# A change to a kernel

A Trainium2 kernel in Tile for eight cores. Each change is traced through the code before it is run; then its result is given, and at the end why.

## The inputs

From the reference program:

~~~python
kernel_name = 'mk_adaln_d1_jaxref_r8_cb290e'
_drawn_inputs = setup_float32
def setup_float32(seed: int=0):
    np.random.seed(seed)
    _w = jnp.asarray
    def _L0_attn_setup():
        import jax, jax.numpy as jnp
        import numpy as np
        B, T, DM = (1, 1024, 128)
        DS, DC, EXP = (16, 4, 2)
        DI = DM * EXP
        key = jax.random.key(0)
        ks = jax.random.split(key, 6)
        sc = lambda k, shape, s: jax.random.normal(k, shape, jnp.float32) * s
        return {'x': jax.random.normal(ks[0], (B, T, DM), jnp.float32), 'W_in': sc(ks[1], (DM, 2 * DI), 0.02), 'conv_w': sc(ks[2], (DI, 1, DC), 0.2), 'conv_b': jnp.zeros((DI,), jnp.float32), 'W_x': sc(ks[3], (DI, 2 * DS + 1), 0.02), 'A_log': jnp.log(jnp.arange(1, DS + 1, dtype=jnp.float32)), 'D': jnp.ones((DI,), jnp.float32), 'W_out': sc(ks[4], (DI, DM), 0.02)}
    _L0_attn_in = _L0_attn_setup()
    def _L0_ffn_setup():
        import jax, jax.numpy as jnp
        import numpy as np
        B, S, D = (4, 256, 128)
        E = 8
        TOPK = 2
        I = 938
        def _swiglu(x, gate_up, down):
            h = jnp.einsum('bsd,fd->bsf', x, gate_up)
            g, u = jnp.split(h, 2, axis=-1)
            return jnp.einsum('bsi,di->bsd', jax.nn.silu(g) * u, down)
        key = jax.random.key(0)
        ks = jax.random.split(key, 6)
        scale = 1.0 / np.sqrt(D)
        return {'hidden_states': jax.random.normal(ks[0], (B, S, D), dtype=jnp.float32), 'gate_weight': jax.random.normal(ks[1], (E, D), dtype=jnp.float32) * scale, 'shared_gate_up': jax.random.normal(ks[2], (2 * I, D), dtype=jnp.float32) * scale, 'shared_down': jax.random.normal(ks[3], (D, I), dtype=jnp.float32) * (1.0 / np.sqrt(I)), 'experts_gate_up': jax.random.normal(ks[4], (E, 2 * I, D), dtype=jnp.float32) * scale, 'experts_down': jax.random.normal(ks[5], (E, D, I), dtype=jnp.float32) * (1.0 / np.sqrt(I))}
    _L0_ffn_in = _L0_ffn_setup()
    _L0_c = _w((lambda *s: np.random.randn(*s).astype(np.float32) * 0.05)(16, 128))
    _L0_wmod = _w((lambda *s: np.random.randn(*s).astype(np.float32) * 0.05)(128, 6 * 128) * 128 ** (-0.5))
    _d = {'L0_attn_x': _L0_attn_in['x'], 'L0_attn_W_in': _L0_attn_in['W_in'], 'L0_attn_conv_w': _L0_attn_in['conv_w'], 'L0_attn_conv_b': _L0_attn_in['conv_b'], 'L0_attn_W_x': _L0_attn_in['W_x'], 'L0_attn_A_log': _L0_attn_in['A_log'], 'L0_attn_D': _L0_attn_in['D'], 'L0_attn_W_out': _L0_attn_in['W_out'], 'L0_ffn_gate_weight': _L0_ffn_in['gate_weight'], 'L0_ffn_shared_gate_up': _L0_ffn_in['shared_gate_up'], 'L0_ffn_shared_down': _L0_ffn_in['shared_down'], 'L0_ffn_experts_gate_up': _L0_ffn_in['experts_gate_up'], 'L0_ffn_experts_down': _L0_ffn_in['experts_down'], 'L0_c': _L0_c, 'L0_wmod': _L0_wmod}
    _x0 = _d['L0_attn_x']
    _d['L0_attn_x'] = jax.random.normal(jax.random.fold_in(jax.random.key(0), 1), (16, 256, 128), dtype=_x0.dtype)
    del _x0
    return _d
def setup_float32(seed=0):
    import zlib
    import numpy as np
    out = dict(_drawn_inputs(seed))
    spreads = {'L0_attn_conv_b': (0.0, 0.1), 'L0_attn_D': (1.0, 0.2)}
    factors = {}
    for name, (base, spread) in spreads.items():
        noise = np.random.default_rng([zlib.crc32(name.encode()), seed]).standard_normal(out[name].shape)
        drawn = base * np.exp(spread * noise) if base else spread * noise
        out[name] = jnp.asarray(drawn.astype(out[name].dtype))
    for name, factor in factors.items():
        out[name] = (out[name] * factor).astype(out[name].dtype)
    return out
def setup_inputs():
    return {k: jnp.asarray(v).astype(jnp.bfloat16) for k, v in setup_float32(0).items()}
~~~

## The kernel

This version passes the check below. Parts that the changes do not touch are left out, as marked.

~~~python
import ml_dtypes
import numpy as np
import concourse.bass as bass
from concourse import mybir
BF = mybir.dt.bfloat16
F32 = mybir.dt.float32
I32 = mybir.dt.int32
ALU = mybir.AluOpType
AF = mybir.ActivationFunctionType
GROUPS = [list(range(8))]
I = 938
NT = 4
EPS = 1e-5
CAP = 96
def input_shard_spec():
    r = ("core_a", "core_b", "hbm")
    return {"L0_attn_x": (r, None, None), "L0_c": (r, None)}
def _consts():
    r = np.arange(128)[:, None]
    t = np.arange(128)[None, :]
    t2 = np.arange(256)[None, :]
    p = np.arange(128)[None, :]
# ... lines 23 to 43 left out
    off, cols, at = {}, [], 0
# ... lines 45 to 50 left out
def kernel(tc, ins, outs):
# ... lines 52 to 56 left out
    CT = cn.shape[1]
    PE, DVE, ACT, POOL, SP = nc.tensor, nc.vector, nc.scalar, nc.gpsimd, nc.sync
    with tc.sbuf_pool(name="w", bufs=1) as wp, tc.sbuf_pool(name="t", bufs=2) as tp, tc.psum_pool(name="ps", bufs=1) as pp:
        def ps(shape, dt, name, tag="b", bufs=6):
            return pp.tile(shape, dt, name=name, tag=tag, bufs=bufs)
        MAN = {mybir.EngineType.PE, mybir.EngineType.DVE, mybir.EngineType.Activation, mybir.EngineType.Pool}
        x_sb = wp.tile([128, 2, 2, 128], BF, name="x_sb")
        cst = wp.tile([128, CT], BF, name="cst")
        crow = wp.tile([2, 128], BF, name="crow")
        rows = wp.tile([13, 128], BF, name="rows")
        sgr = wp.tile([4, 128], BF, name="sgr")
        tails = wp.tile([128, 9, 128], BF, name="tails")
        w_in = wp.tile([128, 512], BF, name="w_in")
        cw = wp.tile([128, 256, 4], BF, name="cw")
        wmod = wp.tile([128, 768], BF, name="wmod")
        w_x = wp.tile([128, 2, 33], BF, name="w_x")
        w_out = wp.tile([128, 2, 128], BF, name="w_out")
# ... lines 74 to 90 left out
        def K(name):
            a, b = off[name]
            return cst[:, a:b]
        guT = wp.tile([128, 8 * 2 * I], BF, name="guT")
        sguT = wp.tile([128, 2 * I], BF, name="sguT")
        dnT = wp.tile([128, 8, 1024], BF, name="dnT")
        sdnT = wp.tile([128, 8, 128], BF, name="sdnT")
# ... lines 98 to 113 left out
        with tc.manual_schedule(engines=MAN):
            zero = wp.tile([128, 512], BF, name="zero")
            DVE.memset(zero[:], 0.0)
            epst = wp.tile([128, 1], F32, name="epst")
            DVE.memset(epst[:], EPS)
            hT = wp.tile([128, 2, 259], BF, name="hT")
            POOL.memset(hT[:, :, 0:3], 0.0)
            halfneg = wp.tile([128, 2], F32, name="halfneg")
            POOL.memset(halfneg[:], -0.5)
            POOL.memset(tails[:, :, 0:86], 0.0)
            pw = pp.tile([128, 512], F32, name="pw", tag="pw", bufs=1)
            def warm(n, cols=512):
                for _ in range(n):
                    PE.matmul(out=pw[:, 0:cols], lhsT=zero[:, 0:128], rhs=zero[:, 0:cols], start=True, stop=True)
            warm(7)
            pr = ps([128, 2], BF, "pr")
            PE.transpose(out=pr[:], in_=crow[:], identity=ident[0:2, 0:2])
            warm(2)
            mv1 = wp.tile([128, NT, 2], F32, name="mv1")
            def stats(srcs, mv, i0):
                sts = []
                for t in srcs:
                    st = tp.tile([128, 6], F32, name="st", bufs=4)
                    DVE.bn_stats(out=st[:], in_=t)
                    sts.append(st)
                for j, st in enumerate(sts):
                    DVE.bn_aggr(out=mv[:, i0 + j, :], in_=st[:])
            rs1 = wp.tile([128, NT], F32, name="rs1")
            ex = wp.tile([128, 2], F32, name="ex")
            sc = wp.tile([128, 2], BF, name="sc")
            wk = wp.tile([128, 4, 256], BF, name="wk")
            xn = wp.tile([128, NT, 128], BF, name="xn")
            pt = [ps([128, 2, 128], BF, f"pt{s}") for s in range(2)]
            for k in range(3):
                POOL.tensor_tensor(out=wk[:, k, :], in0=w_in[:, 0:256], in1=cw[:, :, k], op=ALU.mult)
            zw = wp.tile([128, 256], BF, name="zw")
            POOL.tensor_scalar(out=zw[:], in0=w_in[:, 256:512], scalar1=0.5, scalar2=None, op0=ALU.mult)
            def rstd1(s):
                sl = slice(2 * s, 2 * s + 2)
                ACT.activation(out=rs1[:, sl], in_=mv1[:, sl, 1], func=AF.Ln, bias=epst[:])
                ACT.activation(out=rs1[:, sl], in_=rs1[:, sl], func=AF.Exp, scale=-0.5)
            def norm1(i):
                DVE.tensor_scalar(out=xn[:, i, :], in0=x_sb[:, i // 2, i % 2, :], scalar1=mv1[:, i, 0:1], scalar2=rs1[:, i:i + 1], op0=ALU.subtract, op1=ALU.mult)
                PE.transpose(out=pt[i // 2][:, i % 2, :], in_=xn[:, i, :], identity=ident)
            stats([x_sb[:, 0, i, :] for i in range(2)], mv1, 0)
            rstd1(0)
            stats([x_sb[:, 1, i, :] for i in range(2)], mv1, 2)
            rstd1(1)
            ACT.activation(out=ex[:], in_=pr[:], func=AF.Exp, scale=-1.0)
            ACT.preload_act_table_set("silu_and_others")
            norm1(0)
            norm1(1)
            DVE.tensor_scalar(out=ex[:], in0=ex[:], scalar1=1.0, scalar2=None, op0=ALU.add)
            DVE.reciprocal(out=ex[:], in_=ex[:])
            DVE.tensor_tensor(out=sc[:], in0=ex[:], in1=pr[:], op=ALU.mult)
            pm = ps([128, 4, 2], F32, "pm")
            for k, c0 in enumerate((0, 128, 384, 512)):
                PE.matmul(out=pm[:, k, :], lhsT=wmod[:, c0:c0 + 128], rhs=sc[:], start=True, stop=True)
            norm1(2)
            norm1(3)
            sa = wp.tile([128, 4, 2], F32, name="sa")
            DVE.tensor_copy(out=sa[:, 0::2, :], in_=pm[:, 0::2, :])
            DVE.tensor_scalar(out=sa[:, 1::2, :], in0=pm[:, 1::2, :], scalar1=1.0, scalar2=None, op0=ALU.add)
            gB = wp.tile([128, 2, 2, 128], F32, name="gB")
            wo = wp.tile([128, 2, 2, 128], BF, name="wo")
            graw = wp.tile([128, 2, 2, 128], F32, name="graw")
            sg = wp.tile([128, 2, 2, 128], F32, name="sg")
            pbs = []
            for s in range(2):
                pbs.append(ps([128, 512], F32, "pb"))
                PE.matmul(out=pbs[s][:], lhsT=sc[:, s:s + 1].broadcast_to([128, 128]), rhs=wmod[:, 256:768], start=True, stop=True)
            def gate_sign(eng, gi):
                gr, gs = graw[:, gi, :, :], sg[:, gi, :, :]
                eng.tensor_scalar(out=gs, in0=gr, scalar1=0.0, scalar2=2.0, op0=ALU.is_ge, op1=ALU.mult)
                eng.tensor_scalar(out=gs, in0=gs, scalar1=-1.0, scalar2=None, op0=ALU.add)
                eng.tensor_tensor(out=gr, in0=gr, in1=gs, op=ALU.mult)
            def gate_floor(eng, gi):
                gr, gs = graw[:, gi, :, :], sg[:, gi, :, :]
                eng.tensor_scalar(out=gr, in0=gr, scalar1=0.25, scalar2=None, op0=ALU.max)
                eng.tensor_tensor(out=gB[:, gi, :, :], in0=gr, in1=gs, op=ALU.mult)
            DVE.tensor_scalar(out=hT[:, 0, 3:259].rearrange("d (p a) -> d p a", a=2), in0=pt[0][:].rearrange("d a p -> d p a"), scalar1=sa[:, 1, 0:1], scalar2=sa[:, 0, 0:1], op0=ALU.mult, op1=ALU.add)
            DVE.tensor_tensor(out=wk[:, 3, :], in0=w_in[:, 0:256], in1=cw[:, :, 3], op=ALU.mult)
            ACT.activation(out=hT[:, 1, 3:259].rearrange("d (p a) -> d p a", a=2), in_=pt[1][:].rearrange("d a p -> d p a"), func=AF.Identity, scale=sa[:, 1, 1:2], bias=sa[:, 0, 1:2])
            for gi, c0 in ((0, 0), (1, 384)):
                for s in range(2):
                    ACT.copy(out=graw[:, gi, s, :], in_=pbs[s][:, c0:c0 + 128])
            pr2 = ps([128, 13], BF, "pr2")
            PE.transpose(out=pr2[:], in_=rows[:], identity=ident[0:13, 0:13])
            nA = wp.tile([128, 1], F32, name="nA")
            colv = wp.tile([128, 13], F32, name="colv")
            gwT = wp.tile([128, 8], BF, name="gwT")
            DVE.tensor_copy(out=colv[:], in_=pr2[:, 0:13])
            DVE.tensor_copy(out=gwT[:], in_=pr2[:, 0:8])
            cvb, dvec = colv[:, 8:10], colv[:, 10:12]
            xsT = wp.tile([128, 2, 2, 256], BF, name="xsT")
            szT = [wp.tile([128, 2, 256], BF, name=f"szT{s}") for s in range(2)]
            wbc = wp.tile([128, 2, 2, 8, 16], BF, name="wbc")
            for b in range(2):
                for h in range(2):
                    DVE.tensor_copy(out=wbc[:, h, b, :, :], in_=w_x[:, h, 1 + 16 * b:17 + 16 * b].unsqueeze(1).broadcast_to([128, 8, 16]))
            BCr = [wp.tile([128, 2, 256], BF, name=f"BCr{s}") for s in range(2)]
            pbcs = []
            def conv(s):
                for h in range(2):
                    pc = ps([128, 256], F32, "pc")
                    for k in range(4):
                        PE.matmul(out=pc[:], lhsT=wk[:, k, h * 128:(h + 1) * 128], rhs=hT[:, s, k:k + 256], start=(k == 0), stop=(k == 3))
                    ACT.activation(out=xsT[:, s, h, :], in_=pc[:], func=AF.Silu, bias=cvb[:, h:h + 1])
            def delta(s):
                for a in range(2):
                    i = 2 * s + a
                    for h in range(2):
                        PE.matmul(out=pd[:, i:i + 1], lhsT=xsT[:, s, h, a * 128:(a + 1) * 128], rhs=w_x[:, h, 0:1], start=(h == 0), stop=(h == 1))
            def bc(s):
                pbc = ps([128, 2, 256], F32, f"pbc{s}")
                for b in range(2):
                    for h in range(2):
                        PE.matmul(out=pbc[:, b, :], lhsT=wbc[:, h, b, :, :].rearrange("p a b -> p (a b)"), rhs=xsT[:, s, h, :], start=(h == 0), stop=(h == 1))
                pbcs.append(pbc)
            conv(0)
            conv(1)
            pd = ps([128, NT], F32, "pd")
            bc(0)
            delta(0)
            delta(1)
            bc(1)
            ACT.preload_act_table_set("natural_log_exp_and_others")
            dgD = wp.tile([128, 2, 128], BF, name="dgD")
            for h in range(2):
                DVE.tensor_scalar(out=dgD[:, h, :], in0=ident, scalar1=dvec[:, h:h + 1], scalar2=None, op0=ALU.mult)
            gate_sign(DVE, 0)
            gate_floor(DVE, 0)
            gate_sign(POOL, 1)
            dmin = wp.tile([128, NT], F32, name="dmin")
            DVE.tensor_scalar(out=dmin[:], in0=pd[:], scalar1=30.0, scalar2=None, op0=ALU.min)
            ACT.activation(out=dmin[:], in_=dmin[:], func=AF.Exp)
            ACT.activation(out=dmin[:], in_=dmin[:], func=AF.Ln, bias=1.0)
            ACT.activation(out=nA[:], in_=colv[:, 12:13], func=AF.Exp)
            DVE.tensor_scalar(out=nA[:], in0=nA[:], scalar1=-1.0, scalar2=None, op0=ALU.mult)
            ACT.preload_act_table_set("exp_and_others")
            BC = {(l, s): wp.tile([128, 2, 256], BF, name=f"BC{l}{s}") for l in range(3) for s in range(2)}
            DVE.tensor_copy(out=BCr[0][:], in_=pbcs[0][:])
            pxt = ps([128, NT, 256], BF, "pxt", "a1", 1)
            for i in range(NT):
                for h in range(2):
                    PE.transpose(out=pxt[:, i, h * 128:(h + 1) * 128], in_=xsT[:, i // 2, h, (i % 2) * 128:(i % 2) * 128 + 128], identity=ident)
            warm(2)
            def masked(eng, s, l, b, key):
                eng.tensor_tensor(out=BC[l, s][:, b, :], in0=BCr[s][:, b, :], in1=K(key), op=ALU.mult)
            dl = wp.tile([128, NT], F32, name="dl")
            dlb = wp.tile([128, NT], BF, name="dlb")
            DVE.tensor_tensor(out=dl[:], in0=dmin[:], in1=pd[:], op=ALU.max)
            DVE.tensor_copy(out=dlb[:], in_=dl[:])
            masked(POOL, 0, 2, 1, "c3")
            masked(POOL, 0, 1, 0, "b2")
            LL = wp.tile([128, NT, 256], BF, name="LL")
            l2a = off["l2"][0]
            xsd = wp.tile([128, NT, 256], BF, name="xsd")
            for i in range(2):
                DVE.tensor_scalar(out=LL[:, i, :], in0=cst[:, l2a:l2a + 256], scalar1=dl[:, i:i + 1], scalar2=None, op0=ALU.mult)
            for i in range(2, 4):
                POOL.tensor_tensor(out=LL[:, i, :], in0=cst[:, l2a:l2a + 256], in1=dlb[:, i:i + 1].broadcast_to([128, 256]), op=ALU.mult)
            def gate_w(s):
                POOL.tensor_tensor(out=wo[:, s, :, :], in0=w_out[:], in1=gB[:, 0, s, :].unsqueeze(1).broadcast_to([128, 2, 128]), op=ALU.mult)
            def dB(i):
                return dlb[:, i:i + 1].broadcast_to([128, 128])
            l1 = K("l1")
            pR = ps([128, 2], F32, "pR")
# ... lines 282 to 284 left out
            R1 = wp.tile([128, 2], F32, name="R1")
            DVE.tensor_copy(out=R1[:], in_=pR[:])
            v = {(l, s): wp.tile([128, 256], F32, name=f"v{l}{s}") for l in range(3) for s in range(2)}
            E = {(l, s): wp.tile([128, 256], BF, name=f"E{l}{s}") for l in range(3) for s in range(2)}
            BCS = {(l, s): wp.tile([128, 2, 256], BF, name=f"BCS{l}{s}") for l in range(3) for s in range(2)}
            pv, p12, p3, py, po = {}, {}, {}, {}, {}
            MT = [wp.tile([128, 384], BF, name=f"MT{s}") for s in range(2)]
            t3 = [wp.tile([128, 2, 128], F32, name=f"t3{s}") for s in range(2)]
            yT = [wp.tile([128, 2, 256], BF, name=f"yT{s}") for s in range(2)]
            tz = wp.tile([128, 512], F32, name="tz")
            def cums(s, l):
                if l == 0:
                    pv[0, s] = ps([128, 256], F32, "pv1")
                    PE.matmul(out=pv[0, s][:], lhsT=dB(2 * s), rhs=K("u"), start=True, stop=False)
                    PE.matmul(out=pv[0, s][:, 128:256], lhsT=dB(2 * s + 1), rhs=K("u")[:, 0:128], start=False, stop=True)
                    return
                pv[l, s] = ps([128, 2, 128], F32, f"pv{l + 1}")
                for a in range(2):
                    i = 2 * s + a
                    PE.matmul(out=pv[l, s][:, a, :], lhsT=dB(i), rhs=K(f"m{l + 1}a"), start=True, stop=False)
                    PE.matmul(out=pv[l, s][:, a, :], lhsT=LL[:, i, (l - 1) * 128:l * 128], rhs=K(f"m{l + 1}b"), start=False, stop=True)
            def v0(s):
                DVE.scalar_tensor_tensor(out=v[0, s][:], in0=pv[0, s][:], scalar=R1[:, s:s + 1], in1=K("s1"), op0=ALU.subtract, op1=ALU.mult)
            def absv(l, s):
                ACT.activation(out=v[l, s][:], in_=pv[l, s][:].rearrange("p i b -> p (i b)"), func=AF.Abs)
            def expo(l, s):
                ACT.activation(out=E[l, s][:], in_=v[l, s][:], func=AF.Exp, scale=nA[:])
            def scaled(l, s):
                if l < 2:
                    DVE.tensor_tensor(out=BCS[l, s][:], in0=E[l, s][:].unsqueeze(1).broadcast_to([128, 2, 256]), in1=BC[l, s][:], op=ALU.mult)
                else:
                    DVE.tensor_tensor(out=BCS[2, s][:, 1, :], in0=E[2, s][:], in1=BC[2, s][:, 1, :], op=ALU.mult)
                    DVE.tensor_tensor(out=BCS[2, s][:, 0, :], in0=E[2, s][:], in1=BCr[s][:, 0, :], op=ALU.mult)
            def xscale(i):
                DVE.tensor_scalar(out=xsd[:, i, :], in0=pxt[:, i, :], scalar1=dl[:, i:i + 1], scalar2=None, op0=ALU.mult)
            def bs(l, s, a, b):
                return BCS[l, s][:, 0, a:b]
            def cs(l, s, a, b):
                return BCS[l, s][:, 1, a:b]
            def scores1(s):
                p12[s] = ps([128, 384], F32, f"p12{s}")
                PE.matmul(out=p12[s][:, 0:256], lhsT=bs(0, s, 0, 128), rhs=cs(0, s, 0, 256), start=True, stop=False, skip_group_check=True)
                PE.matmul(out=p12[s][:, 256:384], lhsT=bs(0, s, 128, 256), rhs=cs(0, s, 128, 256), start=False, stop=False, skip_group_check=True)
            def scores3(s):
                p3[s] = ps([128, 2, 128], F32, f"p3{s}")
                for a in range(2):
                    PE.matmul(out=p3[s][:, a, :], lhsT=bs(2, s, a * 128, a * 128 + 128), rhs=cs(2, s, a * 128, a * 128 + 128), start=True, stop=True)
            def zmat(s):
                pz = ps([128, 2, 256], F32, "pz")
                for h in range(2):
                    PE.matmul(out=pz[:, h, :], lhsT=zw[:, h * 128:h * 128 + 128], rhs=hT[:, s, 3:259], start=True, stop=True)
                return pz
            def diag3(s):
                DVE.tensor_tensor(out=t3[s][:], in0=p3[s][:], in1=K("e3").unsqueeze(1).broadcast_to([128, 2, 128]), op=ALU.mult)
            def diag_all(s):
                DVE.tensor_tensor(out=MT[s][:].rearrange("p (a b) -> p a b", b=128)[:, 0::2, :], in0=p12[s][:].rearrange("p (a b) -> p a b", b=128)[:, 0::2, :], in1=t3[s][:], op=ALU.add)
            def level2(s):
                for a in range(2):
                    for b in range(4):
                        c0 = a * 128 + b * 32
                        o0 = 256 * a + b * 32
                        PE.matmul(out=p12[s][b * 32:b * 32 + 32, o0:o0 + 32], lhsT=bs(1, s, c0, c0 + 32), rhs=cs(1, s, c0, c0 + 32), start=False, stop=True, skip_group_check=True, tile_position=(0, 32 * b))
            def skip_term(s):
                py[s] = ps([128, 2, 256], F32, f"py{s}")
                for h in range(2):
                    PE.matmul(out=py[s][:, h, :], lhsT=dgD[:, h, :], rhs=xsT[:, s, h, :], start=True, stop=False, skip_group_check=True)
            def mix(s):
                for h in range(2):
                    hs = slice(h * 128, h * 128 + 128)
                    PE.matmul(out=py[s][:, h, :], lhsT=xsd[:, 2 * s, hs], rhs=MT[s][:, 0:256], start=False, stop=False, skip_group_check=True)
                    PE.matmul(out=py[s][:, h, 128:256], lhsT=xsd[:, 2 * s + 1, hs], rhs=MT[s][:, 256:384], start=False, stop=True, skip_group_check=True)
            def mt_copy(s):
                DVE.tensor_copy(out=MT[s][:, 128:256], in_=p12[s][:, 128:256])
            gate_w(0)
            gate_w(1)
            pix = wp.tile([128, 1], F32, name="pix")
            POOL.tensor_copy(out=pix[:], in_=K("pidx"))
            cums(0, 0)
            cums(0, 2)
            cums(0, 1)
            pz0 = zmat(0)
            v0(0)
            absv(2, 0)
            expo(0, 0)
            masked(DVE, 0, 0, 0, "b1")
            masked(DVE, 0, 0, 1, "c1")
            xscale(0)
            expo(2, 0)
            scaled(0, 0)
            absv(1, 0)
            expo(1, 0)
            scaled(2, 0)
            masked(DVE, 0, 1, 1, "c2")
            ACT.activation(out=tz[:], in_=pz0[:].rearrange("p a b -> p (a b)"), func=AF.Tanh)
            warm(2)
            scores1(0)
            scores3(0)
            skip_term(0)
            ACT.copy(out=BCr[1][:], in_=pbcs[1][:])
            mt_copy(0)
            scaled(1, 0)
            level2(0)
            cums(1, 2)
            cums(1, 1)
            cums(1, 0)
            diag3(0)
            xscale(1)
            diag_all(0)
            for l in (2, 1):
                absv(l, 1)
                expo(l, 1)
            masked(POOL, 1, 2, 1, "c3")
            masked(POOL, 1, 0, 0, "b1")
            masked(POOL, 1, 0, 1, "c1")
            masked(POOL, 1, 1, 0, "b2")
            masked(POOL, 1, 1, 1, "c2")
            DVE.scalar_tensor_tensor(out=szT[0][:].rearrange("p a b -> p (a b)"), in0=tz[:], scalar=1.0, in1=pz0[:].rearrange("p a b -> p (a b)"), op0=ALU.add, op1=ALU.mult)
            mix(0)
            x1 = wp.tile([128, NT, 128], F32, name="x1")
            mv2 = wp.tile([128, NT, 2], F32, name="mv2")
            rs2 = wp.tile([128, NT], F32, name="rs2")
            ve = wp.tile([128, NT], F32, name="ve")
            h2 = wp.tile([128, NT, 128], BF, name="h2")
            h2T = wp.tile([128, 512], BF, name="h2T")
            def gate_mul(s):
                DVE.tensor_tensor(out=yT[s][:], in0=py[s][:], in1=szT[s][:], op=ALU.mult)
            def gate_mm(s):
                po[s] = ps([128, 2, 128], F32, f"po{s}")
                for a in range(2):
                    for h in range(2):
                        PE.matmul(out=po[s][:, a, :], lhsT=yT[s][:, h, a::2], rhs=wo[:, s, h, :], start=(h == 0), stop=(h == 1))
            def resid(s):
                DVE.tensor_tensor(out=x1[:, 2 * s:2 * s + 2, :], in0=po[s][:], in1=x_sb[:, s, :, :], op=ALU.add)
                sts = []
                for a in range(2):
                    st = tp.tile([128, 6], F32, name="st", bufs=4)
                    DVE.bn_stats(out=st[:], in_=x1[:, 2 * s + a, :])
                    sts.append(st)
                return sts
            def rstd2(s, sts):
                sl = slice(2 * s, 2 * s + 2)
                for a in range(2):
                    DVE.bn_aggr(out=mv2[:, 2 * s + a, :], in_=sts[a][:])
                DVE.tensor_scalar(out=ve[:, sl], in0=mv2[:, sl, 1], scalar1=EPS, scalar2=None, op0=ALU.add)
                POOL.tensor_tensor(out=rs2[:, sl], in0=ve[:, sl], in1=halfneg[:], op=ALU.pow)
            def norm2(s):
                for a in range(2):
                    i = 2 * s + a
                    DVE.tensor_scalar(out=h2[:, i, :], in0=x1[:, i, :], scalar1=mv2[:, i, 0:1], scalar2=rs2[:, i:i + 1], op0=ALU.subtract, op1=ALU.mult)
            def norm2T_split(s):
                for a in range(2):
                    i = 2 * s + a
                    ph = ps([128, 128], BF, "ph")
                    PE.transpose(out=ph[:], in_=h2[:, i, :], identity=ident)
                    dst = h2T[:, i * 128:i * 128 + 128]
                    if a == 0:
                        ACT.activation(out=dst, in_=ph[:], func=AF.Identity, scale=sa[:, 3, s:s + 1], bias=sa[:, 2, s:s + 1])
                    else:
                        DVE.tensor_scalar(out=dst, in0=ph[:], scalar1=sa[:, 3, s:s + 1], scalar2=sa[:, 2, s:s + 1], op0=ALU.mult, op1=ALU.add)
            def norm2T(s):
                ph = ps([128, 2, 128], BF, "ph")
                for a in range(2):
                    PE.transpose(out=ph[:, a, :], in_=h2[:, 2 * s + a, :], identity=ident)
                ACT.activation(out=h2T[:, s * 256:s * 256 + 256], in_=ph[:].rearrange("p a b -> p (a b)"), func=AF.Identity, scale=sa[:, 3, s:s + 1], bias=sa[:, 2, s:s + 1])
            gate_mul(0)
            ptl = ps([128, 8, 128], BF, "ptl")
# ... lines 451 to 454 left out
            PE.transpose(out=pts[:, 128:132], in_=sgr[:], identity=ident[0:4, 0:4])
            ACT.copy(out=dnT[:, 7, :], in_=ptl[:].rearrange("p e d -> p (e d)"))
            gate_mm(0)
            v0(1)
            expo(0, 1)
            for i in (2, 3):
                ACT.mul(out=xsd[:, i, :], in_=pxt[:, i, :], mul=dl[:, i:i + 1])
            ACT.preload_act_table_set("silu_and_others")
            st0 = resid(0)
            rstd2(0, st0)
            scaled(2, 1)
            iota6 = wp.tile([128, CAP, 6], BF, name="iota6")
            POOL.tensor_copy(out=iota6[:], in_=K("iota").unsqueeze(2).broadcast_to([128, CAP, 6]))
            gate_floor(POOL, 1)
            scaled(0, 1)
            warm(6)
            scores3(1)
            warm(1, 384)
            scores1(1)
            warm(1, 384)
            norm2(0)
            norm2T_split(0)
            mt_copy(1)
            hs_ = wp.tile([128, 8, 512], BF, name="hs_")
            def shared_up(s, c, fused=True):
                c0 = c * 128 if c < 7 else 810
                t0 = s * 256
                pgu = ps([128, 2, 256], F32, "pgu")
                for k in range(2):
                    PE.matmul(out=pgu[:, k, :], lhsT=sguT[:, k * I + c0:k * I + c0 + 128], rhs=h2T[:, t0:t0 + 256], start=True, stop=True)
                sl = tp.tile([128, 256], BF, name="sl", bufs=4)
                ACT.activation(out=sl[:], in_=pgu[:, 0, :], func=AF.Silu)
                if fused:
                    DVE.tensor_tensor(out=hs_[:, c, t0:t0 + 256], in0=pgu[:, 1, :], in1=sl[:], op=ALU.mult)
                    return
                su = tp.tile([128, 256], BF, name="su", bufs=4)
                ACT.copy(out=su[:], in_=pgu[:, 1, :])
                POOL.tensor_tensor(out=hs_[:, c, t0:t0 + 256], in0=su[:], in1=sl[:], op=ALU.mult)
            def shared_down(i):
                for c in range(8):
                    PE.matmul(out=accs[i // 2][:, i % 2, :], lhsT=hs_[:, c, i * 128:(i + 1) * 128], rhs=sdnT[:, c, :], start=(c == 0 and i % 2 == 0), stop=False, skip_group_check=True)
            m8 = wp.tile([128, NT, 8], F32, name="m8")
            sel = wp.tile([128, NT, 8], BF, name="sel")
            ee = wp.tile([128, NT, 8], F32, name="ee")
            kc = [wp.tile([128, 2, 2, 8], BF, name=f"kc{s}") for s in range(2)]
            k1f = wp.tile([128, NT, 8], F32, name="k1f")
            P = wp.tile([128, NT, CAP, 6], BF, name="P")
            P01 = wp.tile([128, NT, 2, CAP], BF, name="P01")
            XT = [wp.tile([128, 8, CAP], BF, name=f"XT{s}") for s in range(2)]
            pls = []
            def logits(s):
                pls.append(ps([128, 2, 8], F32, "pl"))
                for a in range(2):
                    i = 2 * s + a
                    PE.matmul(out=pls[s][:, a, :], lhsT=h2T[:, i * 128:(i + 1) * 128], rhs=gwT[:], start=True, stop=True)
            def select(s):
                tl = slice(2 * s, 2 * s + 2)
                for a in range(2):
                    DVE.max(out=m8[:, 2 * s + a, :], in_=pls[s][:, a, :])
                DVE.tensor_tensor(out=sel[:, tl, :], in0=pls[s][:], in1=m8[:, tl, 1:2].broadcast_to([128, 2, 8]), op=ALU.is_ge)
                DVE.tensor_tensor(out=ee[:, tl, :], in0=pls[s][:], in1=m8[:, tl, 0:1].broadcast_to([128, 2, 8]), op=ALU.subtract)
            def rank(s):
                tl = slice(2 * s, 2 * s + 2)
                prk = ps([128, 2, 8], F32, "prk")
                PE.matmul(out=prk[:].rearrange("p a b -> p (a b)"), lhsT=K("us"), rhs=sel[:, tl, :].rearrange("p a b -> p (a b)"), start=True, stop=False, skip_group_check=True)
                PE.matmul(out=prk[:, 1, :], lhsT=K("u")[:, 128:256], rhs=sel[:, 2 * s, :], start=False, stop=True, skip_group_check=True)
                DVE.scalar_tensor_tensor(out=k1f[:, tl, :], in0=prk[:], scalar=1.0, in1=sel[:, tl, :], op0=ALU.add, op1=ALU.mult)
            def slots(s):
                tl = slice(2 * s, 2 * s + 2)
                DVE.tensor_copy(out=kc[s][:, 0, :, :], in_=k1f[:, tl, :])
            def onehot01(s, e):
                for a in range(2):
                    i = 2 * s + a
                    DVE.tensor_scalar(out=P01[:, i, e, :], in0=K("iota"), scalar1=k1f[:, i, e:e + 1], scalar2=None, op0=ALU.is_equal)
            def onehot(s):
                for a in range(2):
                    i = 2 * s + a
                    DVE.tensor_tensor(out=P[:, i, :, :], in0=iota6[:], in1=kc[s][:, 0, a, 2:8].unsqueeze(1).broadcast_to([128, CAP, 6]), op=ALU.is_equal)
            def gather01(s, e):
                px = ps([128, CAP], F32, "px")
                for a in range(2):
                    PE.matmul(out=px[:], lhsT=h2[:, 2 * s + a, :], rhs=P01[:, 2 * s + a, e, :], start=(a == 0), stop=(a == 1))
                ACT.activation(out=XT[s][:, e, :], in_=px[:], func=AF.Identity, scale=sa[:, 3, s:s + 1], bias=sa[:, 2, s:s + 1])
            def gather(s, j0, j1, eng):
                px = ps([128, (j1 - j0) * 6], F32, "px")
                for a in range(2):
                    PE.matmul(out=px[:], lhsT=h2[:, 2 * s + a, :], rhs=P[:, 2 * s + a, j0:j1, :].rearrange("p j e -> p (j e)"), start=(a == 0), stop=(a == 1))
                dst = XT[s][:, 2:8, j0:j1].rearrange("d e j -> d j e")
                srcv = px[:].rearrange("d (j e) -> d j e", e=6)
                if eng is ACT:
                    ACT.activation(out=dst, in_=srcv, func=AF.Identity, scale=sa[:, 3, s:s + 1], bias=sa[:, 2, s:s + 1])
                else:
                    DVE.tensor_scalar(out=dst, in0=srcv, scalar1=sa[:, 3, s:s + 1], scalar2=sa[:, 2, s:s + 1], op0=ALU.mult, op1=ALU.add)
            rows_d = [nc.dram_tensor(f"kc_rows{s}", [32, 128], BF) for s in range(2)]
            kcB = [wp.tile([CAP, 2, 2, 8, 128], BF, name=f"kcB{s}") for s in range(2)]
            def rows_out(s):
                pk = ps([32, 128], BF, "pk")
                PE.transpose(out=pk[:], in_=kc[s][:].rearrange("p k a b -> p (k a b)"), identity=ident)
                kT = wp.tile([32, 128], BF, name=f"kT{s}")
                ACT.copy(out=kT[:], in_=pk[:])
                SP.dma_start(out=rows_d[s][:], in_=kT[:])
            def rows_in(s):
                SP.dma_start(out=kcB[s][:].rearrange("p k i e t -> p (k i e t)"), in_=rows_d[s][:].rearrange("(o r) t -> o (r t)", o=1).broadcast_to([CAP, 4096]))
            om = wp.tile([128, 1], BF, name="om")
            omf = wp.tile([1, 1], F32, name="omf")
            flag = wp.tile([1, 1], I32, name="flag")
            en = wp.tile([128, NT, 8], F32, name="en")
            cwt = wp.tile([128, NT, 8], F32, name="cwt")
            zs = wp.tile([128, 2, NT], F32, name="zs")
# ... lines 564 to 578 left out
            def small(n=1):
                for _ in range(n):
                    if chain:
                        chain.pop(0)()
            hhs, PTs, ys = {}, {}, {}
            def up(n, k0, k1):
                s, e = n // 8, n % 8
                if k0 == 0:
                    hhs[n] = tp.tile([128, 8, CAP], BF, name="hh", bufs=3)
                w = k1 - k0
                pg = ps([128, 4, CAP], F32, "pg")
                pu = ps([128, 4, CAP], F32, "pu")
                for t, b in ((pg, 0), (pu, I)):
                    for c in range(k0, k1):
                        c0 = e * 2 * I + b + (c * 128 if c < 7 else 810)
                        PE.matmul(out=t[:, c - k0, :], lhsT=guT[:, c0:c0 + 128], rhs=XT[s][:, e, :], start=True, stop=True)
                sl = tp.tile([128, 4, CAP], BF, name="sle", bufs=3)
                ACT.activation(out=sl[:, 0:w, :], in_=pg[:, 0:w, :], func=AF.Silu)
                DVE.tensor_tensor(out=hhs[n][:, k0:k1, :], in0=pu[:, 0:w, :], in1=sl[:, 0:w, :], op=ALU.mult)
                small(1)
            def down(n):
                s, e = n // 8, n % 8
                small(1)
                py2 = ps([CAP, 128], F32, "py2")
                ys[n] = tp.tile([CAP, 128], BF, name="ye", bufs=12)
                for c in range(8):
                    PE.matmul(out=py2[:], lhsT=hhs[n][:, c, :], rhs=dnT[:, c, e * 128:e * 128 + 128], start=(c == 0), stop=(c == 7))
                ACT.copy(out=ys[n][:], in_=py2[:])
            def onehot_T(n):
                s, e = n // 8, n % 8
                PTs[n] = tp.tile([CAP, 2, 128], BF, name="PT", bufs=12)
                DVE.tensor_scalar(out=PTs[n][:], in0=kcB[s][:, 0, :, e, :], scalar1=pix[0:CAP, :], scalar2=None, op0=ALU.is_equal)
                POOL.tensor_tensor(out=PTs[n][:], in0=PTs[n][:], in1=kcB[s][:, 1, :, e, :], op=ALU.mult)
            def combine(n):
                s, e = n // 8, n % 8
                for a in range(2):
                    PE.matmul(out=accs[s][:, a, :], lhsT=PTs[n][:, a, :], rhs=ys[n][:], start=False, stop=(e == 7), skip_group_check=True)
            fin = [wp.tile([128, 256], BF, name=f"fin{s}") for s in range(2)]
            gate_t = wp.tile([128, 2, 128], F32, name="gate_t")
            def final(s):
                sl2 = slice(2 * s, 2 * s + 2)
                dst = fin[s][:].rearrange("p (a d) -> p a d", a=2)
                DVE.tensor_tensor(out=gate_t[:], in0=accs[s][:], in1=gB[:, 1, s, :].unsqueeze(1).broadcast_to([128, 2, 128]), op=ALU.mult)
                DVE.tensor_tensor(out=dst, in0=gate_t[:], in1=x1[:, sl2, :], op=ALU.add)
            allf = [wp.tile([128, 8, 256], BF, name=f"allf{s}") for s in range(2)]
            def send(cc, s):
                cc.remote_dma_broadcast_einops(allf[s][:], fin[s][:], remote_sem=cc.sems[s], repeat="R p f -> S p R f")
                cc.wait_inc(cc.sems[s], 16, acquire=[allf[s][:]])
                SP.dma_start(out=out_d[s::2].rearrange("r (p a) d -> p r (a d)", a=2), in_=allf[s][:])
            FILL = {1: [(0, 3, False)], 2: [(0, 4, False)], 3: [(0, 5, False)], 4: [(0, 6, False), (0, 7)], 5: [(1, 0, False)], 6: [(1, 1, False)], 7: [(1, 2, False)], 8: [(1, 3)], 9: [(1, 4)], 10: [(1, 5)], 11: [(1, 6)], 12: [(1, 7)]}
            SHARED_DOWN = {9: (0, 1), 13: (2, 3)}
            COMBINE = {9: (0, 1), 10: (2, 3, 4), 11: (5, 6, 7), 13: (8, 9), 14: (10, 11), 15: (12, 13)}
            DISPATCH = {7: (0, 1), 8: (2, 3, 4), 9: (5, 6, 7), 11: (8, 9), 12: (10, 11), 13: (12, 13), 14: (14, 15)}
            def step(n, mid=None):
                up(n, 0, 4)
                if mid:
                    mid()
                if n < 15:
                    up(n, 4, 8)
                else:
                    up(n, 4, 6)
                    down(14)
                    up(n, 6, 8)
                for a in FILL.get(n, ()):
                    shared_up(*a)
                    small(1)
                for i in SHARED_DOWN.get(n, ()):
                    shared_down(i)
                for m in COMBINE.get(n, ()):
                    combine(m)
                if 0 < n < 15:
                    down(n - 1)
                for m in DISPATCH.get(n, ()):
                    onehot_T(m)
                if n == 12:
                    final(0)
            H = CAP // 2
# ... lines 656 to 664 left out
            shared_up(0, 2, False)
            scaled(1, 1)
            level2(1)
            diag3(1)
# ... lines 669 to 673 left out
            pz1 = zmat(1)
            ACT.activation(out=szT[1][:], in_=pz1[:], func=AF.Silu, scale=2.0)
            skip_term(1)
            mix(1)
            gate_mul(1)
            def gather_rest(s):
                gather(s, 0, H, ACT)
                gather(s, H, CAP, (DVE, ACT)[s])
            step(1, lambda: gather_rest(0))
            gate_mm(1)
            ACT.copy(out=sguT[:, 1872:1876], in_=pts[:, 128:132])
# ... lines 685 to 707 left out
            def overflow():
                pom = ps([1, 128], BF, "pom")
                PE.transpose(out=pom[:], in_=om[:], identity=ident)
                DVE.tensor_reduce(out=omf[:], in_=pom[:], axis=mybir.AxisListType.X, op=ALU.max)
                DVE.tensor_scalar(out=flag[:], in0=omf[:], scalar1=float(CAP), scalar2=None, op0=ALU.is_gt)
# ... lines 713 to 717 left out
            with tc.If(flag_v > 0):
                cwo = wp.tile([128, NT, 8], F32, name="cwo")
                for s in range(2):
                    DVE.scalar_tensor_tensor(out=cwo[:, 2 * s:2 * s + 2, :], in0=k1f[:, 2 * s:2 * s + 2, :], scalar=float(CAP), in1=kc[s][:, 1, :, :], op0=ALU.is_gt, op1=ALU.mult)
                hf = wp.tile([128, 8, 512], BF, name="hf")
                slf = wp.tile([128, 512], BF, name="slf")
                tmp = wp.tile([128, 128], F32, name="tmp")
# ... lines 725 to 739 left out
            accs = [pp.tile([128, 2, 128], F32, name=f"acc{s}", tag=("pw", "a1")[s], bufs=1) for s in range(2)]
# ... lines 741 to 754 left out
~~~

## The check

Each version is built for the chip and then run in the instruction-level simulator with its race detector on. The run must end, and the outputs must be finite and agree with the reference within bounds. A version can fail by a data race, a semaphore race, a deadlock, NaN or inf, wrong values, a read of memory that it has not written, or a refusal by the build. The simulator fills memory that was never written with NaN and refuses most reads of bytes that still belong to an earlier tile. Tile gives a tile its slot at its first write; tiles of one tag take their slots in the order in which the code first writes them, while other ready work may be reordered; a deadlock over slots is found when the kernel is built. The race detector takes semaphore waits and drains, with what follows from them, as order. Queue order serves between TensorE's matmuls and transposes, except in the row-tile case below; on another engine it does not order a compute instruction's write after an earlier compute instruction's read, whatever the distance. It also counts as data races, when nothing orders them, two engines on one PSUM bank and 32-partition quadrant, reads included; two matmuls from different row tiles of one tiling mode into one bank and quadrant; and two Pool instructions in which different Q7 cores both read or both write the same 16 partitions, the cores being counted from each operand's start partition. A wait on an engine's compute instruction covers its earlier compute instructions. Most reads of SBUF or PSUM bytes last written under another tensor's name are refused, padding included.

## Change 1, to the kernel above

~~~diff
--- before.py
+++ after.py
@@ -148,6 +148,8 @@
                 POOL.tensor_tensor(out=wk[:, k, :], in0=w_in[:, 0:256], in1=cw[:, :, k], op=ALU.mult)
             zw = wp.tile([128, 256], BF, name="zw")
             POOL.tensor_scalar(out=zw[:], in0=w_in[:, 256:512], scalar1=0.5, scalar2=None, op0=ALU.mult)
+            s2 = wp.tile([128, 256], BF, name="s2")
+            POOL.tensor_scalar(out=s2[:], in0=K("b2"), scalar1=-2.0, scalar2=1.0, op0=ALU.mult, op1=ALU.add)
             def rstd1(s):
                 sl = slice(2 * s, 2 * s + 2)
                 ACT.activation(out=rs1[:, sl], in_=mv1[:, sl, 1], func=AF.Ln, bias=epst[:])
@@ -172,31 +174,30 @@
             norm1(2)
             norm1(3)
             sa = wp.tile([128, 4, 2], F32, name="sa")
+            DVE.tensor_tensor(out=wk[:, 3, :], in0=w_in[:, 0:256], in1=cw[:, :, 3], op=ALU.mult)
             DVE.tensor_copy(out=sa[:, 0::2, :], in_=pm[:, 0::2, :])
             DVE.tensor_scalar(out=sa[:, 1::2, :], in0=pm[:, 1::2, :], scalar1=1.0, scalar2=None, op0=ALU.add)
             gB = wp.tile([128, 2, 2, 128], F32, name="gB")
             wo = wp.tile([128, 2, 2, 128], BF, name="wo")
             graw = wp.tile([128, 2, 2, 128], F32, name="graw")
             sg = wp.tile([128, 2, 2, 128], F32, name="sg")
-            pbs = []
+            pbs = ps([128, 2, 2, 128], F32, "pb", "a1", 1)
             for s in range(2):
-                pbs.append(ps([128, 512], F32, "pb"))
-                PE.matmul(out=pbs[s][:], lhsT=sc[:, s:s + 1].broadcast_to([128, 128]), rhs=wmod[:, 256:768], start=True, stop=True)
-            def gate_sign(eng, gi):
+                PE.matmul(out=pbs[:, s, :, :], lhsT=sc[:, s:s + 1].broadcast_to([128, 128]), rhs=wmod[:].rearrange("p (a b) -> p a b", a=2)[:, :, 256:384], start=True, stop=True)
+            def gate_clamp(eng, gi):
                 gr, gs = graw[:, gi, :, :], sg[:, gi, :, :]
-                eng.tensor_scalar(out=gs, in0=gr, scalar1=0.0, scalar2=2.0, op0=ALU.is_ge, op1=ALU.mult)
-                eng.tensor_scalar(out=gs, in0=gs, scalar1=-1.0, scalar2=None, op0=ALU.add)
-                eng.tensor_tensor(out=gr, in0=gr, in1=gs, op=ALU.mult)
-            def gate_floor(eng, gi):
-                gr, gs = graw[:, gi, :, :], sg[:, gi, :, :]
-                eng.tensor_scalar(out=gr, in0=gr, scalar1=0.25, scalar2=None, op0=ALU.max)
-                eng.tensor_tensor(out=gB[:, gi, :, :], in0=gr, in1=gs, op=ALU.mult)
+                return [
+                    lambda: eng.tensor_scalar(out=gs, in0=gr, scalar1=0.0, scalar2=2.0, op0=ALU.is_ge, op1=ALU.mult),
+                    lambda: eng.tensor_scalar(out=gs, in0=gs, scalar1=-1.0, scalar2=None, op0=ALU.add),
+                    lambda: eng.tensor_tensor(out=gr, in0=gr, in1=gs, op=ALU.mult),
+                    lambda: eng.tensor_scalar(out=gr, in0=gr, scalar1=0.25, scalar2=None, op0=ALU.max),
+                    lambda: eng.tensor_tensor(out=gB[:, gi, :, :], in0=gr, in1=gs, op=ALU.mult),
+                ]
             DVE.tensor_scalar(out=hT[:, 0, 3:259].rearrange("d (p a) -> d p a", a=2), in0=pt[0][:].rearrange("d a p -> d p a"), scalar1=sa[:, 1, 0:1], scalar2=sa[:, 0, 0:1], op0=ALU.mult, op1=ALU.add)
-            DVE.tensor_tensor(out=wk[:, 3, :], in0=w_in[:, 0:256], in1=cw[:, :, 3], op=ALU.mult)
             ACT.activation(out=hT[:, 1, 3:259].rearrange("d (p a) -> d p a", a=2), in_=pt[1][:].rearrange("d a p -> d p a"), func=AF.Identity, scale=sa[:, 1, 1:2], bias=sa[:, 0, 1:2])
-            for gi, c0 in ((0, 0), (1, 384)):
-                for s in range(2):
-                    ACT.copy(out=graw[:, gi, s, :], in_=pbs[s][:, c0:c0 + 128])
+            def gate_copy(gi):
+                ACT.copy(out=graw[:, gi, :, :], in_=pbs[:, :, gi, :])
+            gate_copy(0)
             pr2 = ps([128, 13], BF, "pr2")
             PE.transpose(out=pr2[:], in_=rows[:], identity=ident[0:13, 0:13])
             nA = wp.tile([128, 1], F32, name="nA")
@@ -241,18 +242,18 @@
             dgD = wp.tile([128, 2, 128], BF, name="dgD")
             for h in range(2):
                 DVE.tensor_scalar(out=dgD[:, h, :], in0=ident, scalar1=dvec[:, h:h + 1], scalar2=None, op0=ALU.mult)
-            gate_sign(DVE, 0)
-            gate_floor(DVE, 0)
-            gate_sign(POOL, 1)
+            for op in gate_clamp(DVE, 0):
+                op()
+            gate_ops = gate_clamp(POOL, 1)
             dmin = wp.tile([128, NT], F32, name="dmin")
             DVE.tensor_scalar(out=dmin[:], in0=pd[:], scalar1=30.0, scalar2=None, op0=ALU.min)
+            DVE.tensor_copy(out=BCr[0][:], in_=pbcs[0][:])
             ACT.activation(out=dmin[:], in_=dmin[:], func=AF.Exp)
             ACT.activation(out=dmin[:], in_=dmin[:], func=AF.Ln, bias=1.0)
             ACT.activation(out=nA[:], in_=colv[:, 12:13], func=AF.Exp)
-            DVE.tensor_scalar(out=nA[:], in0=nA[:], scalar1=-1.0, scalar2=None, op0=ALU.mult)
+            gate_copy(1)
             ACT.preload_act_table_set("exp_and_others")
             BC = {(l, s): wp.tile([128, 2, 256], BF, name=f"BC{l}{s}") for l in range(3) for s in range(2)}
-            DVE.tensor_copy(out=BCr[0][:], in_=pbcs[0][:])
             pxt = ps([128, NT, 256], BF, "pxt", "a1", 1)
             for i in range(NT):
                 for h in range(2):
@@ -262,10 +263,13 @@
                 eng.tensor_tensor(out=BC[l, s][:, b, :], in0=BCr[s][:, b, :], in1=K(key), op=ALU.mult)
             dl = wp.tile([128, NT], F32, name="dl")
             dlb = wp.tile([128, NT], BF, name="dlb")
+            masked(DVE, 0, 0, 0, "b1")
+            masked(DVE, 0, 0, 1, "c1")
+            masked(POOL, 0, 2, 1, "c3")
+            masked(POOL, 0, 1, 0, "b2")
+            masked(POOL, 0, 1, 1, "c2")
             DVE.tensor_tensor(out=dl[:], in0=dmin[:], in1=pd[:], op=ALU.max)
             DVE.tensor_copy(out=dlb[:], in_=dl[:])
-            masked(POOL, 0, 2, 1, "c3")
-            masked(POOL, 0, 1, 0, "b2")
             LL = wp.tile([128, NT, 256], BF, name="LL")
             l2a = off["l2"][0]
             xsd = wp.tile([128, NT, 256], BF, name="xsd")
@@ -363,32 +367,30 @@
             cums(0, 2)
             cums(0, 1)
             pz0 = zmat(0)
+            DVE.tensor_scalar(out=nA[:], in0=nA[:], scalar1=-1.0, scalar2=None, op0=ALU.mult)
             v0(0)
             absv(2, 0)
+            DVE.tensor_tensor(out=v[1, 0][:], in0=pv[1, 0][:].rearrange("p i b -> p (i b)"), in1=s2[:], op=ALU.mult)
             expo(0, 0)
-            masked(DVE, 0, 0, 0, "b1")
-            masked(DVE, 0, 0, 1, "c1")
-            xscale(0)
             expo(2, 0)
+            expo(1, 0)
+            ACT.activation(out=tz[:], in_=pz0[:].rearrange("p a b -> p (a b)"), func=AF.Tanh)
             scaled(0, 0)
-            absv(1, 0)
-            expo(1, 0)
             scaled(2, 0)
-            masked(DVE, 0, 1, 1, "c2")
-            ACT.activation(out=tz[:], in_=pz0[:].rearrange("p a b -> p (a b)"), func=AF.Tanh)
             warm(2)
             scores1(0)
             scores3(0)
             skip_term(0)
+            for i in range(2):
+                ACT.mul(out=xsd[:, i, :], in_=pxt[:, i, :], mul=dl[:, i:i + 1])
             ACT.copy(out=BCr[1][:], in_=pbcs[1][:])
+            scaled(1, 0)
             mt_copy(0)
-            scaled(1, 0)
             level2(0)
             cums(1, 2)
             cums(1, 1)
             cums(1, 0)
             diag3(0)
-            xscale(1)
             diag_all(0)
             for l in (2, 1):
                 absv(l, 1)
@@ -465,7 +467,6 @@
             scaled(2, 1)
             iota6 = wp.tile([128, CAP, 6], BF, name="iota6")
             POOL.tensor_copy(out=iota6[:], in_=K("iota").unsqueeze(2).broadcast_to([128, CAP, 6]))
-            gate_floor(POOL, 1)
             scaled(0, 1)
             warm(6)
             scores3(1)
@@ -630,6 +631,8 @@
             COMBINE = {9: (0, 1), 10: (2, 3, 4), 11: (5, 6, 7), 13: (8, 9), 14: (10, 11), 15: (12, 13)}
             DISPATCH = {7: (0, 1), 8: (2, 3, 4), 9: (5, 6, 7), 11: (8, 9), 12: (10, 11), 13: (12, 13), 14: (14, 15)}
             def step(n, mid=None):
+                if gate_ops and n:
+                    gate_ops.pop(0)()
                 up(n, 0, 4)
                 if mid:
                     mid()
~~~

### Trace

1. Hunks in the diff's order.
 - New SBUF tile `s2` [128,256] BF, written by POOL from `K("b2")`.
 - `wk[:, 3, :]` moves earlier on DVE. `pbs` changes from two [128,512] tiles of tag "b" to one [128,2,2,128] F32 tile of tag "a1". `gate_sign`/`gate_floor` become the list `gate_clamp`. The gate copies become `gate_copy(gi)`.
 - Gate 0 runs at once on DVE, and gate 1 becomes `gate_ops`. The `BCr[0]` copy moves up, the `nA` negation leaves, and `gate_copy(1)` enters before `pxt`.
 - The level masks of sequence 0 move ahead of `dl`; `c2` goes to POOL.
 - `nA` is negated after `zmat(0)`. `absv(1, 0)` becomes a DVE multiply by `s2`. `xscale(0)` and `xscale(1)` become `ACT.mul`. `scaled(1, 0)` and `mt_copy(0)` swap.
 - The late `gate_floor(POOL, 1)` goes. `step` pops one gate op.

2. `pbs` indices. `wmod[:].rearrange("p (a b) -> p a b", a=2)[:, :, 256:384]` has b = 384, so a=0 gives columns 256..383 and a=1 gives 640..767. The old product took 256..767 and read c0 = 0 and 384, which are columns 256..383 and 640..767. These are the same columns. The output `pbs[:, s, :, :]` has 256 columns, equal to the rhs count. `gate_copy(gi)` reads `pbs[:, :, gi, :]` as [128, s, d] into `graw[:, gi, :, :]`, also [128, s, d]. The gates match.

3. Does the second `start=True` (s=1) harm s=0? Both halves share one bank: 2*2*128*4 = 2048 bytes. The Trainium skill's PSUM page says that `first_mm` clears bits and not data, and nothing accumulates onto s=0 afterwards. Its values survive to the copies.

4. Tag "a1", one slot: `pbs`, then `pxt` (4*256*2 = 2048 bytes), and later `accs[1]`. Could `pxt` wait for ever on `pbs`? The last reader of `pbs` is `gate_copy(1)` on ACT, placed before the `pxt` transposes. On ACT it stands behind the Exp and Ln on `dmin` and the Exp into `nA`. Those need `pd`, made by `delta(0)` and `delta(1)`, which PE issues before `pxt`, and the DVE minimum. DVE before that minimum needs `gate_copy(0)`, `colv` and `pbcs`-free work. No edge leads back to a PE instruction after `pxt`, so the chain ends. All 1024 elements of `pxt` are transposed in before `ACT.mul` reads any.

5. Tag "b", six slots, two tiles fewer. Around sequence 0 the first writes run `pbc0, pd, pbc1, pR, pv1, pv3, pv2, pz, p12, p3, py`. `pbc1` stays until `ACT.copy(out=BCr[1][:], ...)`. If `p12[0]` had to wait for that slot, ACT would first do the three `expo`, the Tanh and the two `ACT.mul`; these need `pv`, `pz0`, `pxt` and `dl`, all made before `scores1(0)`. No cycle. Next, `cums(1, 2)`, `cums(1, 1)` and `cums(1, 0)` need three slots beside `pz0, p12, p3, py0`, making seven. The last waits for `diag3(0)` to free `p3`; on DVE that follows `scaled(1, 0)` and `mt_copy(0)`, which need `scores1(0)` and earlier work. It is freed.

6. `scaled(1, 0)` before `mt_copy(0)`: `level2` needs both scaled halves, and writes o0 = 0..96 and 256..352, each 32 wide, so columns 0..127 and 256..383. `mt_copy` reads 128..255. The values do not meet; the shared bank is ordered by the dependency tracking. `diag_all(0)` still follows `level2(0)`.

7. `nA` negation. `ACT.activation(out=nA[:], ..., func=AF.Exp)` precedes it, and the first `expo(0, 0)` follows it. Every `expo` therefore sees the negative value. No printed line between reads `nA`.

8. Masks of sequence 0. `BCr[0]` is copied before `masked(DVE, 0, 0, 0, "b1")`. The five masks b1, c1, c3, b2 and c2 are all written, and `scaled(0/2/1, 0)` come later. `scaled(2, 0)` takes raw `BCr[0][:, 0, :]` as before. Nothing is missing.

9. `xsd[:, 0]` and `xsd[:, 1]` now come from `ACT.mul(..., mul=dl[:, i:i + 1])`, the form already used for i = 2, 3. ACT may read PSUM. They are written before `mix(0)`. No `xscale` call remains needed.

10. Table sets. `gate_copy(1)` runs under the log/exp set; copies are in every set by the skill's ScalarE page. Exp and Tanh then run under `exp_and_others`, which holds both.

11. Gate 1. `gate_ops` has five entries; `if gate_ops and n` pops at n = 1, 2, 3, 4, 5, giving is_ge, add, mult, max, mult in that order. `gr` and `gs` are bound per call of `gate_clamp`, so gi stays 1. At n = 5, `gB[:, 1]` is written; the first printed reader is `final(0)` at n = 12. The old order of the five operations is kept. POOL operands are all SBUF; after `gate_copy(1)`, `graw[:, 1]` is present. The calls for n above 1 are not printed.

12. `v[1, 0] = pv[1, 0] * s2`, with `s2 = 1 - 2*b2`: -1 where b2 is 1, +1 elsewhere. DVE reads one PSUM and one SBUF operand, which is legal, and `s2` is wholly written by POOL before it. Does this equal the absolute value? It does where b2 marks every position before the partition's reference. Where such a position had b2 = 0, v would be negative. With `nA` between -1 and -16 and `dl` near 0.69, 28 tokens at state 16 would give exp(310), inf, and inf times a zero mask is NaN.

13. Which shape b2 has lies in `_consts`, left out. `wbc` gives 8 copies of 16 states, so 8 references. Level 3 masks only C with "c3" and leaves B whole, which suits ownership by the C position, where B masks cover everything before the reference. Under that convention `s2` is the exact sign, and positions past the segment are positive. The other convention, B owning one segment, would bring the NaN. The printed lines do not decide it.

14. `wk[:, 3, :]` earlier on DVE reads only `w_in` and `cw`; `conv` comes later. `s2` adds 512 bytes per partition, a small growth.

15. Weighing: slots, indices, order and operands close. The riskiest new access is the multiply of `pv[1, 0]` by `s2`; its bytes are closed by the `POOL.tensor_scalar(out=s2[:], ...)` line, its sign only by an unseen mask. The forecast is a pass, with NaN from an overflowing exponent as the main alternative.

Verdict before the run: it passes the check (chance of passing: 73 in 100).

### Result

The version passed the check.

## Why change 1 passed

A near version deadlocked:

~~~text
concourse.bass_interp.DeadlockException: Deadlock detected!
Tile pb_233 (needed by I-234, InstMatmult from kernel.py::185) is waiting for a slot of tag 'pw' of pool 'ps' (bufs=1); all of that tag's slots are held by pw_164.
If the tiles on a line above must be live at the same time, raise bufs= for their tag or give some of them another tag.
Core 0, ins I-238, InstTensorCopy from kernel.py::199 deadlocked waiting for instruction I-234, InstMatmult from kernel.py::185 to complete in instruction I-238
Core 0, ins I-240, InstMatmult from kernel.py::202 deadlocked waiting for instruction I-234, InstMatmult from kernel.py::185 to start in instruction I-240
[cut]
~~~

From that version to this one:

~~~diff
--- before.py
+++ after.py
@@ -149,4 +149,6 @@
             zw = wp.tile([128, 256], BF, name="zw")
             POOL.tensor_scalar(out=zw[:], in0=w_in[:, 256:512], scalar1=0.5, scalar2=None, op0=ALU.mult)
+            s2 = wp.tile([128, 256], BF, name="s2")
+            POOL.tensor_scalar(out=s2[:], in0=K("b2"), scalar1=-2.0, scalar2=1.0, op0=ALU.mult, op1=ALU.add)
             def rstd1(s):
                 sl = slice(2 * s, 2 * s + 2)
@@ -180,8 +182,7 @@
             graw = wp.tile([128, 2, 2, 128], F32, name="graw")
             sg = wp.tile([128, 2, 2, 128], F32, name="sg")
-            pbs = []
+            pbs = ps([128, 2, 2, 128], F32, "pb", "a1", 1)
             for s in range(2):
-                pbs.append(ps([128, 512], F32, "pb", *((("a1", 1), ("pw", 1))[s])))
-                PE.matmul(out=pbs[s][:], lhsT=sc[:, s:s + 1].broadcast_to([128, 128]), rhs=wmod[:, 256:768], start=True, stop=True)
+                PE.matmul(out=pbs[:, s, :, :], lhsT=sc[:, s:s + 1].broadcast_to([128, 128]), rhs=wmod[:].rearrange("p (a b) -> p a b", a=2)[:, :, 256:384], start=True, stop=True)
             def gate_clamp(eng, gi):
                 gr, gs = graw[:, gi, :, :], sg[:, gi, :, :]
@@ -196,6 +197,5 @@
             ACT.activation(out=hT[:, 1, 3:259].rearrange("d (p a) -> d p a", a=2), in_=pt[1][:].rearrange("d a p -> d p a"), func=AF.Identity, scale=sa[:, 1, 1:2], bias=sa[:, 0, 1:2])
             def gate_copy(gi):
-                for s in range(2):
-                    ACT.copy(out=graw[:, gi, s, :], in_=pbs[s][:, 384 * gi:384 * gi + 128])
+                ACT.copy(out=graw[:, gi, :, :], in_=pbs[:, :, gi, :])
             gate_copy(0)
             pr2 = ps([128, 13], BF, "pr2")
@@ -371,5 +371,5 @@
             v0(0)
             absv(2, 0)
-            DVE.tensor_scalar(out=v[1, 0][:], in0=pv[1, 0][:].rearrange("p i b -> p (i b)"), scalar1=0.0, scalar2=None, op0=ALU.abs_max)
+            DVE.tensor_tensor(out=v[1, 0][:], in0=pv[1, 0][:].rearrange("p i b -> p (i b)"), in1=s2[:], op=ALU.mult)
             expo(0, 0)
             expo(2, 0)
~~~

The place most open to breaking is the slot of the gate product. In the near version its second tile took tag "pw" with one buffer, through `*((("a1", 1), ("pw", 1))[s])`. The message says that `pb_233`, needed by a matmul, waits for a slot of tag 'pw' and that `pw_164` holds it. `pw` is the scratch tile of `warm`, and `warm(2)`, `warm(6)` and others still write it further down. Its slot therefore cannot be released before the gate matmul, while later instructions stand behind that matmul: a cycle.

The passing version leaves `pw` alone: `pbs = ps([128, 2, 2, 128], F32, "pb", "a1", 1)`. Only the 256 needed columns per sequence are multiplied, so both sequences fill one tile of 2*2*128*4 = 2048 bytes. Tag "a1" next serves `pxt`, first written after `gate_copy(1)`, the last reader of `pbs`; what that copy stands behind on ACT is fed by matmuls issued before the `pxt` transposes. The deciding rule comes from the message: with one buffer, a new tile waits until the holder is released.

The sign product by `s2` gives the absolute value only if the unseen "b2" marks exactly the negative positions; the pass agrees with that.

On a chip. No chip run of this version is shown, and a pass in the simulator leaves that open.

The trace in hindsight. The forecast was right. Step 4 decided it: it followed ACT from `gate_copy(1)` back to `pd` and found no edge from `pxt`. Step 3 recounted the shared bank correctly.

Step 2 says "The old product took 256..767 and read c0 = 0 and 384"; recounted, 256+0 and 256+384 = 640, so its columns hold.

Steps 12 and 13 rest on `_consts`, left out. The doubt whether `s2` carries the right sign is settled by the result for these inputs. Step 5's slot count rests partly on left-out lines, and the pass closes the deadlock doubt. Step 11 rests on calls of `step` beyond n = 1 that are not printed; the outputs agreeing fits its count.

To carry over. When a PSUM tile is moved to a one-buffer tag, check whether the tag's present holder is still used later in the code, and trace its last reader back for any edge to the new tile's first write.
